# A change to a kernel

A Trainium2 kernel in raw Bass. Each change is traced through the code before it is run; then its result is given, and at the end why.

## The inputs

From the reference program:

~~~python
kernel_name = 'mk_recurrent_d1_jaxref_r2_96d178'
~~~

The reference program's inputs, by name, type and shape:

~~~text
L0_attn_x: float32 [8, 1024, 512]
L0_attn_local_qkv_w: float32 [512, 384]
L0_attn_sparse_qkv_w: float32 [512, 384]
L0_attn_memory_bank: float32 [64, 128]
L0_attn_memory_proj_w: float32 [512, 128]
L0_attn_mem_out_w: float32 [256, 128]
L0_attn_mem_out_b: float32 [128]
L0_attn_pred_in_w: float32 [512, 128]
L0_attn_pred_in_b: float32 [128]
L0_attn_pred1_w: float32 [128, 256]
L0_attn_pred1_b: float32 [256]
L0_attn_pred2_w: float32 [256, 128]
L0_attn_pred2_b: float32 [128]
L0_attn_warboss_w: float32 [512, 512]
L0_attn_warboss_b: float32 [512]
L0_ffn_w1: float32 [512, 2048]
L0_ffn_b1: float32 [2048]
L0_ffn_w2: float32 [2048, 512]
L0_ffn_b2: float32 [512]
~~~

## The kernel

This version passes the check below. Parts that the changes do not touch are left out, as marked.

~~~python
from contextlib import ExitStack
from dataclasses import dataclass
import concourse.bass as bass
from concourse import mybir
F32 = mybir.dt.float32
F32R = mybir.dt.float32r
I32 = mybir.dt.int32
ALU = mybir.AluOpType
ACT = mybir.ActivationFunctionType
AX_X = mybir.AxisListType.X
P = 128
B, S, D = 8, 1024, 512
HD, MEM = 128, 64
WIDTH = 2048
KT = D // P
HALF = 512
TILES = S // P
HTILES = HALF // P
# ... lines 19 to 22 left out
STEPS = 2 + (2 * ROUNDS - 1) + (2 * ROUNDS_S - 1) + 2
SCALE = HD ** -0.5
EPS = 1e-5
LOWEST, HIGHEST = -3.0e38, 3.0e38
RSQRT_SEED = float(0x5F3759DF)
NEWTON = 3
# ... lines 29 to 38 stand in the diff
T_QL, T_QS, T_MEM, T_PRED = range(4)
def jobs(n):
    return FIRST_JOBS if n == 0 else JOBS
ORDER = [(n, name) for n in range(HALVES) for name in jobs(n) if n < LAST or name[:2] != "tr"]
PLACE = {job: KT + i for i, job in enumerate(ORDER)}
OF_PLACE = {p: job for job, p in PLACE.items()}
def product(nc, out, w_hi, w_lo, x_hi, x_lo, first, last):
    nc.tensor.matmul(out, w_hi, x_hi, start=first, stop=False)
    nc.tensor.matmul(out, w_hi, x_lo, start=False, stop=False)
    return nc.tensor.matmul(out, w_lo, x_hi, start=False, stop=last)
def build(nc, x, w, out):
    xnT_d = nc.dram_tensor("xnT_scratch", [2 * B, P, KT, 2, HALF], F32)
    kv_d = nc.dram_tensor("kv_scratch", [B, P, 8, 2, HALF], F32)
    tile_d = nc.dram_tensor("tile_scratch", [B * TILES, P, 2, 4, P], F32)
    ffn_d = nc.dram_tensor("ffn_scratch", [CH, P, 2, 2, D], F32)
    with ExitStack() as outer:
        def sb(name, shape, dt):
            return outer.enter_context(nc.sbuf_tensor(name, shape, dt))
        def sem(name):
            return outer.enter_context(nc.semaphore(name))
        ident = sb("ident", [P, P], F32)
        ww_hi = sb("ww_hi", [P, KT, D], F32R)
        with nc.sbuf_tensor("ww_raw", [P, KT, D], F32) as ww_raw:
            pass
        ww_lo = sb("ww_lo", [P, KT, D], F32R)
        b2, half_bias, small = sb("b2", [P, D], F32), sb("half_bias", [P, D], F32), sb("small", [P, P], F32)
        ranks = sb("ranks", [P, 2 * P], F32)
        xnT, ks, kl = (sb("xnT", [P, 2, KT, 2, HALF], F32R), sb("ks", [P, 2, 2, HALF], F32R),
                       sb("kl", [P, 2, 2, HALF], F32R))
# ... lines 68 to 70 left out
        shared = Shared(
            ident=ident, ww_hi=ww_hi, ww_lo=ww_lo, ww_raw=ww_raw, b2=b2, half_bias=half_bias, small=small, ranks=ranks,
            xnT=xnT, ks=ks, kl=kl, tl0=tl0, tl1=tl1, w10=w10,
            ffn=ffn, w11=sb("w1_1", [P, 2, D], F32R), w12=None, w20=sb("w2_0", [P, 2, D], F32R), early=sb("early", [P, 4, S], F32),
            scores=outer.enter_context(nc.psum_tensor("scores", [P, S], F32)),
            kv_st=sem("kv_st"), bank_read=sem("bank_read"), tiles_st=sem("tiles_st"),
# ... lines 77 to 81 left out
        first = stage1(nc, outer, x, w, xnT_d, kv_d, tile_d, ffn_d, shared)
# ... lines 83 to 174 left out
HI, LOW = 0, 1
W1, W2 = 0, 1
def stage1(nc, outer, x, w, xnT_d, kv_d, tile_d, ffn_d, shared):
    ident, ww_hi, ww_lo = shared.ident, shared.ww_hi, shared.ww_lo
    b2, half_bias, b1 = shared.b2, shared.half_bias, shared.small[:, 0:CH]
    xnT = shared.xnT
    scores = shared.scores
    kv_st, tiles_st = shared.kv_st, shared.tiles_st
    XP, PIN, WT = range(3)
    LO = ["xp", "pin", "gelu", "wt"]
# ... lines 185 to 191 stand in the diff
        def sb(name, shape, dt):
            return ctx.enter_context(nc.sbuf_tensor(name, shape, dt))
        def sem(name):
# ... lines 195 to 202 stand in the diff
        bm = sb("bm", [P, P], F32)
        bm_hi = sb("bm_hi", [P, P], F32R)
        bm_lo = sb("bm_lo", [P, P], F32R)
        xin = shared.early[:, 0:2, :].rearrange("p a (t d) -> p (a t) d", d=D)
        xn = shared.early[:, 2:4, :].rearrange("p a (t d) -> p (a t) d", d=D)
# ... lines 208 to 224 left out
        shared.w12 = sb("w1_2", [P, 2, D], F32R)
        kth, nms, mxl, nml, sums, inv = shared.scalars()
        ps = ctx.enter_context(nc.psum_tensor("ps1", [P, BANKS, 512], F32))
        mp_in = sem("mp_in")
        w_in = [sem(f"w_in{k}") for k in range(KT)]
# ... lines 230 to 232 left out
        rows_in = sem("rows_in")
        ffn_in = sem("ffn_in")
        ffn_h = sem("ffn_h")
# ... lines 236 to 241 stand in the diff
        w_split = sem("w_split")
        sm_split = sem("sm_split")
        bkT_ps = sem("bkT_ps")
# ... lines 245 to 256 left out
        job_done = sem("job_done")
        bank_read = shared.bank_read
# ... lines 259 to 263 left out
        inv_ready = sem("inv_ready")
        wn_ready = sem("wn_ready")
        wn_step = sem("wn_step")
        xnT_st = sem("xnT_st")
# ... lines 268 to 274 stand in the diff
        def lo(n, name):
            return n * len(LO) + LO.index(name) + 1
        def first(n):
            return n == 0
        def sync(sp):
# ... lines 280 to 284 left out
            for k in range(KT):
# ... lines 286 to 307 left out
            def load_ffn(chunk):
                raw = ffn[:, :, LOW, :].bitcast(F32)
# ... lines 310 to 315 left out
            def first_tile():
                sp.wait_ge(kv_st, 32 * (LAST - 2))
                sp.wait_ge(tiles_st, 16 * (LAST - 2))
                sp.dma_start(shared.tl0[:, :, :, :].bitcast(F32).rearrange("p i s n -> p (i s n)"),
                             tile_d[0, :, :, :, :].rearrange("p i s n -> p (i s n)")).then_inc(shared.tl0_first, 16)
                sp.dma_start(shared.ks[:, :, :, :].bitcast(F32).rearrange("p u s n -> p (u s n)"),
                             kv_d[0, :, U_KS:U_KS + 2, :, :].rearrange("p u s n -> p (u s n)"))\
                    .then_inc(shared.ks_first, 16)
            def first_local():
                sp.dma_start(shared.kl[:, :, :, :].bitcast(F32).rearrange("p u s n -> p (u s n)"),
# ... lines 326 to 332 stand in the diff
                sp.dma_start(shared.tl1[:, :, :, :].bitcast(F32).rearrange("p i s n -> p (i s n)"),
                             tile_d[1, :, :, :, :].rearrange("p i s n -> p (i s n)")).then_inc(shared.tl1_first, 16)
                sp.dma_start(shared.w10[:, :, :].bitcast(F32).rearrange("p s n -> p (s n)"),
                             ffn_d[0, :, W1, :, :].rearrange("p s n -> p (s n)")).then_inc(shared.w10_first, 16)
# ... lines 337 to 343 left out
            def steps(b):
                for hh in range(2):
                    n = 2 * b + hh
                    def load_half():
                        sp.wait_ge(xn_ready, n + 2)
                        sp.dma_start(xin[:, :, :],
                                     x[bass.ds(b + 1, 1), hh * HALF:(hh + 1) * HALF, :]
                                     .rearrange("a (t p) d -> p (a t) d", p=P)).then_inc(x_in, 16)
                    if n < LAST - 1:
                        load_half()
                    if n == LAST:
                        first_slot()
                    sp.wait_ge(xlo_ready, KT * (n + 1))
                    sp.dma_start(xnT_d[bass.ds(n, 1), :, :, :, :].rearrange("a p k s n -> p (a k s) n"),
                                 xnT[:, hh, :, :, :].bitcast(F32).rearrange("p k s n -> p (k s) n")).then_inc(xnT_st, 16)
                    def store_kv(first_slot):
                        own = slice(first_slot, first_slot + 2)
                        sp.dma_start(kv_d[bass.ds(b, 1), :, :, :, :]
                                     .rearrange("a p (u h) s n -> p (a u) h (s n)", h=2)[:, own, hh, :],
                                     kv_out[:, own, :, :].bitcast(F32).rearrange("p u s n -> p u (s n)")).then_inc(kv_st, 16)
                    if n == LAST - 2:
                        first_tile()
                    if n == LAST - 1:
                        first_local()
                    def store_ffn():
                        sp.wait_ge(ffn_l, n + 1)
                        sp.dma_start(ffn_d[bass.ds(n, 1), :, :, :, :].rearrange("a p i s n -> p (a i s n)"),
# ... lines 371 to 377 stand in the diff
                        sp.dma_start(tile_d[bass.ds(n * HTILES, HTILES), :, :, :, :]
                                     .rearrange("t p i s n -> p t (i s n)"),
                                     tiles_out[:, :, :, :, :].bitcast(F32).rearrange("p t i s n -> p t (i s n)"))\
                            .then_inc(tiles_st, 16)
                    if first(n):
# ... lines 383 to 385 left out
                    if n < LAST:
                        load_ffn(n + 1)
                    else:
# ... lines 389 to 395 stand in the diff
            sp.wait_ge(xnT_st, 16 * 2 * B)
        def gpsimd(pool):
            pool.memset(sm[MEM:P, 6, :], 0.0).then_inc(consts, 1)
            pool.wait_ge(consts, 1)
            pool.memset(ident[:, :], 0.0).then_inc(consts, 1)
            pool.wait_ge(consts, 2)
            pool.affine_select(out=ident[:, :], in_=ident[:, :], compare_op=ALU.not_equal, fill=1.0,
                               base=0, pattern=[[-1, P]], channel_multiplier=1).then_inc(consts, 1)
            def left(value, hi, ready):
                pool.tensor_tensor(value, value.bitcast(F32), hi.bitcast(F32), ALU.subtract).then_inc(ready, 1)
            def steps(b):
# ... lines 407 to 421 stand in the diff
                            pool.wait_ge(ffn_h, n + 1)
                            left(ffn[:, :, LOW, :], ffn[:, :, HI, :], ffn_l)
            for b in range(B):
                steps(b)
        def scalar(act):
            def weights(k):
                act.wait_ge(w_in[k], 32)
# ... lines 429 to 435 stand in the diff
            nc.scalar.activation(wp_hi[:, :, 0:2 * P], wp[:, :, 0:2 * P], ACT.Copy).then_inc(w_h, 1)
            for k in (0, 1):
                weights(k)
            for k in range(KT):
# ... lines 440 to 443 left out
            def steps(b):
                for hh in range(2):
                    n = 2 * b + hh
                    for name in jobs(n):
                        if (n, name) not in PLACE:
                            continue
                        src = ps[:, bank(n, name), :]
                        act.wait_ge(job_done, done(n, name))
                        if name == "mp":
                            last = nc.scalar.activation(act_hi[:, XP, :], src, ACT.Copy)
                        elif name == "pi":
                            last = nc.scalar.activation(act_hi[:, PIN, :], src, ACT.Identity, bias=b_pi[:, :])
                        elif name == "wt":
                            last = nc.scalar.activation(act_hi[:, WT, :], src, ACT.Copy)
                        elif name == "ms":
# ... lines 459 to 462 left out
                        elif name in ("p1a", "p1b"):
                            c = int(name == "p1b")
                            last = nc.scalar.activation(gelu[:, c, :], src, ACT.Gelu, bias=b_p1[:, c:c + 1])
                        elif name in ("ql", "qs", "p2", "mo"):
                            if name == "ql":
                                if first(n):
# ... lines 469 to 472 left out
                            slot = {"ql": T_QL, "qs": T_QS, "p2": T_PRED, "mo": T_MEM}[name]
                            value = tiles_out[:, :, LOW, slot, :].bitcast(F32)
                            high = tiles_out[:, :, HI, slot, :]
                            src = src.rearrange("p (t n) -> p t n", n=P)
                            if name in ("p2", "mo"):
                                bias = b_p2 if name == "p2" else b_mo
                                nc.scalar.activation(value, src, ACT.Identity, bias=bias[:, :])
                                last = nc.scalar.activation(high, src, ACT.Identity, bias=bias[:, :])
                            else:
                                nc.scalar.activation(value, src, ACT.Copy)
                                last = nc.scalar.activation(high, src, ACT.Copy)
                        elif name in ("kl", "ks"):
                            if name == "kl":
                                if not first(n):
# ... lines 487 to 499 stand in the diff
                                act.wait_ge(xlo_ready, KT * (n + 1))
                                if not first(n):
                                    act.wait_ge(xnT_st, 16 * n)
                            last = nc.scalar.activation(xnT[:, 1 - hh, k, HI, :], src, ACT.Copy)
                        last.then_inc(bank_read, 1)
                        if (n, name) == (0, "mp"):
                            act.wait_ge(bkT_ps, 1)
                            for j in range(2):
                                nc.scalar.activation(bkT[:, j, :], scores[:, 0:MEM], ACT.Copy)
                                last = nc.scalar.activation(bkT_s[:, 0, j, :], scores[:, 0:MEM], ACT.Copy)
                            last.then_inc(bkT_out, 1)
                        if (n, name) == (0, "ms"):
                            act.wait_ge(bm_ps, 1)
                            nc.scalar.activation(bm[:, :], scores[:, 0:P], ACT.Copy)
                            nc.scalar.activation(bm_hi[:, :], scores[:, 0:P], ACT.Copy).then_inc(bm_out, 1)
                        if name == MIXING_BEHIND and n in MIXING_AT:
                            k = MIXING_AT.index(n)
                            act.wait_ge(ww_in, 16)
                            nc.scalar.activation(ww_hi[:, k, :], shared.ww_raw[:, k, :], ACT.Copy).then_inc(ww_h, 1)
                        if (n, name) == (LAST - 1, "qs"):
                            act.wait_ge(shared.ss_done, 1)
                            nc.scalar.activation(shared.sc(), scores[:, :], ACT.Copy, scale=SCALE)\
                                .then_inc(shared.sc_ready, 1)
                        if (n, name) == (LAST, "pi"):
# ... lines 524 to 529 left out
                        if (n, name) == (LAST, "mo"):
                            act.wait_ge(shared.invl_ready, 1)
                            nc.scalar.activation(shared.prob(0), shared.prob(0), ACT.Copy, scale=inv[:, 0:1])\
# ... lines 533 to 539 left out
        def vector(dve):
            def subtract(out, value, hi):
                return nc.vector.tensor_tensor(out, value, hi.bitcast(F32), ALU.subtract)
            def layer_norm_parts(n):
# ... lines 544 to 552 left out
                for t in range(HTILES):
                    if first(n):
# ... lines 555 to 561 left out
                link(nc.vector.tensor_scalar(var[:, :], mv[:, :, 1], EPS, None, ALU.add))
                link(nc.vector.tensor_scalar(rstd[:, :].bitcast(I32), var[:, :].bitcast(I32),
                                             -0.5, RSQRT_SEED, ALU.mult, ALU.add))
                link(nc.vector.tensor_scalar(var[:, :], var[:, :], -0.5, None, ALU.mult))
                for _ in range(NEWTON):
                    link(nc.vector.tensor_tensor(nt[:, :], rstd[:, :], rstd[:, :], ALU.mult))
                    link(nc.vector.tensor_tensor(nt[:, :], nt[:, :], var[:, :], ALU.mult))
                    link(nc.vector.scalar_tensor_tensor(out=rstd[:, :], in0=nt[:, :], scalar=1.5, in1=rstd[:, :],
                                                        op0=ALU.add, op1=ALU.mult))
                yield
                for t in range(HTILES):
                    last = nc.vector.tensor_scalar(xn[:, t, :], xin[:, t, :], mv[:, t, 0:1],
                                                   rstd[:, t:t + 1], ALU.subtract, ALU.mult)
                    if first(n) and t < HTILES - 1:
# ... lines 576 to 581 left out
            nc.vector.tensor_tensor(bm_lo[MEM:P, :], ident[MEM:P, :], ident[MEM:P, :], ALU.subtract)
            layer_norm(0)
            parts = {0: layer_norm_parts(1)}
            dve.wait_ge(w_h, 1)
# ... lines 586 to 592 stand in the diff
                subtract(wp_lo[:, :, c], wp[:, :, c], wp_hi[:, :, c]).then_inc(w_split, 1)
            dve.wait_ge(w_h, 1 + KT)
            low_weights(QL, 1)
            low_weights(QS, 1)
            def small_weights():
# ... lines 598 to 601 left out
                subtract(sm_lo[:, :, :], sm[:, 0:6, :], sm_hi[:, :, :]).then_inc(sm_split, 1)
            top_l, top_s, ranked = shared.top_l(), shared.top_s(), shared.ranked()
            larger, smaller, step = shared.larger(), shared.smaller(), shared.step
            def first_search():
                done = [1]
                def count(ins):
                    ins.then_inc(step, 1)
                    done[0] += 1
                    return done[0]
# ... lines 611 to 616 left out
                for r in range(ROUNDS):
                    own = slice(8 * r, 8 * r + 8)
                    dve.wait_ge(step, l_step)
                    l_step = count(nc.vector.max(top_l[:, own], larger[:, :]))
                    if r < ROUNDS_S:
                        own_s = slice(1 + 8 * r, 9 + 8 * r)
# ... lines 623 to 643 left out
            def steps(b):
                for hh in range(2):
                    n = 2 * b + hh
                    dve.wait_ge(bank_read, done(n, "mp"))
                    subtract(act_lo[:, XP, :], ps[:, bank(n, "mp"), :], act_hi[:, XP, :]).then_inc(lo_ready, 1)
                    if first(n):
                        dve.wait_ge(bkT_out, 1)
                        subtract(bkT_s[:, 1, :, :], bkT[:, :, :], bkT_s[:, 0, :, :]).then_inc(bkT_split, 1)
# ... lines 652 to 654 left out
                    dve.wait_ge(bank_read, done(n, "pi"))
                    nc.vector.scalar_tensor_tensor(out=act_lo[:, PIN, :], in0=ps[:, bank(n, "pi"), :],
                                                   scalar=b_pi[:, :], in1=act_hi[:, PIN, :].bitcast(F32),
                                                   op0=ALU.add, op1=ALU.subtract).then_inc(lo_ready, 1)
# ... lines 659 to 668 left out
                    dve.wait_ge(job_done, done(n, "ms"))
# ... lines 670 to 681 left out
                    dve.wait_ge(bank_read, done(n, "ms"))
# ... lines 683 to 692 left out
                    if first(n):
                        dve.wait_ge(bm_out, 1)
                        subtract(bm_lo[0:MEM, :], bm[0:MEM, :], bm_hi[0:MEM, :]).then_inc(bm_split, 1)
# ... lines 696 to 698 left out
                    dve.wait_ge(bank_read, done(n, "p1b"))
                    nc.vector.tensor_copy(gelu_hi[:, :, :], gelu[:, :, :]).then_inc(ghi_ready, 1)
                    dve.wait_ge(ghi_ready, n + 1)
                    subtract(gelu_lo[:, :, :], gelu[:, :, :], gelu_hi[:, :, :]).then_inc(lo_ready, 1)
                    if n >= LAST - 1:
                        next(rounds)
                    dve.wait_ge(bank_read, done(n, "wt"))
                    subtract(act_hi[MEM:P, WT, :], ps[MEM:P, bank(n, "wt"), :], act_hi[MEM:P, WT, :]).then_inc(lo_ready, 1)
                    if n == LAST - 1:
                        next(rounds)
                    if n == LAST:
# ... lines 710 to 712 left out
                    for k in range(KT):
                        dve.wait_ge(bank_read, done(n, f"tr{k}"))
                        subtract(xnT[:, 1 - hh, k, LOW, :], ps[:, bank(n, f"tr{k}"), :],
                                 xnT[:, 1 - hh, k, HI, :]).then_inc(xlo_ready, 1)
                    if first(n):
                        dve.wait_ge(rows_in, 16 * 2)
                        nc.vector.tensor_scalar(half_bias[:, :], half_bias[:, :], 0.5, None, ALU.mult)
                    if n < LAST - 1:
                        layer_norm(n + 2)
                    if n in MIXING_AT:
                        k = MIXING_AT.index(n)
                        dve.wait_ge(ww_h, k + 1)
                        subtract(ww_lo[:, k, :], shared.ww_raw[:, k, :], ww_hi[:, k, :])
                    if n == LAST - 1:
# ... lines 727 to 730 left out
        def tensor(pe):
            def transposes(k, bk):
                for t in range(HTILES):
                    last = nc.tensor.transpose(ps[:, bk, t * P:(t + 1) * P], xn[:, t, k * P:(k + 1) * P],
                                               ident[:, :])
                return last
            pe.wait_ge(consts, CONSTS)
# ... lines 738 to 744 stand in the diff
                else:
                    pe.wait_ge(xn_ready, 1)
                for k in range(KT):
                    last = first_transposes(t, k)
                    if t == HTILES - 1:
                        last.then_inc(job_done, 1)
            def first_projections():
                dst = [ps[:, bank(0, name), :] for name in ("mp", "pi")]
                for k in range(KT):
                    pe.wait_ge(bank_read, k + 1)
                    if k == 0:
                        pe.wait_ge(w_first, 1)
                    for d, m in zip(dst, (MP, PI)):
                        c = slice(m * P, (m + 1) * P)
                        nc.tensor.matmul(d, wp_hi[:, k, c], xnT[:, 0, k, HI, :], start=k == 0, stop=False)
                        nc.tensor.matmul(d, wp_lo[:, k, c], xnT[:, 0, k, HI, :], start=False, stop=False)
                for d, m in zip(dst, (MP, PI)):
                    c = slice(m * P, (m + 1) * P)
                    for k in range(KT):
                        pe.wait_ge(xlo_ready, k + 1)
                        last = nc.tensor.matmul(d, wp_hi[:, k, c], xnT[:, 0, k, LOW, :], start=False, stop=k == KT - 1)
                    last.then_inc(job_done, 1)
                    if m == MP:
                        pe.wait_ge(sm_in, 16 * SM_LOADS)
                        nc.tensor.transpose(scores[:, 0:MEM], sm[0:MEM, 6, :], ident[0:MEM, 0:MEM]).then_inc(bkT_ps, 1)
            def bank_projection():
                pe.wait_ge(bkT_split, 1)
                pe.wait_ge(sm_split, 2)
                product(nc, scores[:, 0:P], bkT_s[:, 0, :, :], bkT_s[:, 1, :, :], sm_hi[:, 1, :],
                        sm_lo[:, 1, :], True, True).then_inc(bm_ps, 1)
            def first_scores(slot, keys, ready):
# ... lines 776 to 780 left out
            def steps(b):
                for hh in range(2):
                    n = 2 * b + hh
                    for name in jobs(n):
# ... lines 785 to 787 left out
                        dst = ps[:, bk, :]
                        free = bank_free(n, name)
                        if free is not None:
                            pe.wait_ge(bank_read, free)
# ... lines 792 to 794 left out
                            elif previous[:2] == "tr":
                                pe.wait_ge(xlo_ready, KT * (before + 1) + int(previous[2]) + 1)
                        columns = {"mp": MP, "pi": PI, "ql": QL, "qs": QS, "kl": KL, "ks": KS}
                        if name in columns:
                            c = slice(columns[name] * P, (columns[name] + 1) * P)
                            if first(n) and name in ("ql", "qs", "kl", "ks"):
                                pe.wait_ge(w_split, ("ql", "qs", "kl", "ks").index(name) + 1)
                            for k in range(KT):
                                if name == "mp":
                                    pe.wait_ge(xlo_ready, KT * n + k + 1)
                                last = product(nc, dst, wp_hi[:, k, c], wp_lo[:, k, c], xnT[:, hh, k, HI, :],
                                               xnT[:, hh, k, LOW, :], k == 0, k == KT - 1)
                        elif name == "ms":
                            pe.wait_ge(lo_ready, lo(n, "xp"))
                            if first(n):
                                pe.wait_ge(bkT_split, 1)
                            for t in range(HTILES):
                                c = slice(t * P, (t + 1) * P)
                                nc.tensor.matmul(dst[:, 2 * t * MEM:2 * (t + 1) * MEM], act_hi[:, XP, c],
                                                 bkT_s[:, :, 0, :], start=True, stop=False)
                                last = nc.tensor.matmul(dst[:, 2 * t * MEM:(2 * t + 1) * MEM], act_lo[:, XP, c],
                                                        bkT_s[:, 0, 0, :], start=False, stop=True)
                        elif name in ("p1a", "p1b"):
                            c = 2 + int(name == "p1b")
                            pe.wait_ge(lo_ready, lo(n, "pin"))
                            if first(n):
                                pe.wait_ge(sm_split, 2)
                            last = product(nc, dst, sm_hi[:, c, :], sm_lo[:, c, :], act_hi[:, PIN, :],
                                           act_lo[:, PIN, :], True, True)
                        elif name == "wt":
                            pe.wait_ge(wn_ready, n + 1)
                            for t in range(HTILES):
                                last = nc.tensor.transpose(ps[:, bk, t * P:(t + 1) * P], we[:, t, :, :],
                                                           ident[:, :])
                        elif name == "p2":
                            pe.wait_ge(lo_ready, lo(n, "gelu"))
                            for c in range(2):
                                last = product(nc, dst, sm_hi[:, 4 + c, :], sm_lo[:, 4 + c, :],
                                               gelu_hi[:, c, :], gelu_lo[:, c, :], c == 0, c == 1)
                        elif name == "mo":
                            pe.wait_ge(lo_ready, lo(n, "wt"))
                            if first(n):
                                pe.wait_ge(bm_split, 1)
                            product(nc, dst, sm_hi[:, 0, :], sm_lo[:, 0, :], act_hi[:, XP, :],
# ... lines 839 to 855 stand in the diff
                            last = transposes(int(name[2]), bk)
                        last.then_inc(job_done, 1)
                        if (n, name) == (0, "ms"):
                            bank_projection()
                        if (n, name) == (LAST - 1, "qs"):
                            pe.wait_ge(shared.tl0_first, 16)
                            pe.wait_ge(shared.ks_first, 16)
                            first_scores(T_QS, shared.ks, shared.ss_done)
                        if (n, name) == (LAST, "pi"):
                            pe.wait_ge(shared.kl_first, 16)
                            pe.wait_ge(shared.sc_ready, 1)
                            first_scores(T_QL, shared.kl, shared.sl_done)
# ... lines 868 to 871 left out
def stage2(nc, outer, x, xnT_d, kv_d, tile_d, ffn_d, shared, out):
    ident, ww_hi, ww_lo = shared.ident, shared.ww_hi, shared.ww_lo
    b2, half_bias, b1 = shared.b2, shared.half_bias, shared.small[:, 0:CH]
    xnT = shared.xnT
# ... lines 876 to 881 left out
    with ExitStack() as ctx:
        def sb(name, shape, dt):
            return ctx.enter_context(nc.sbuf_tensor(name, shape, dt))
        def sem(name):
            return outer.enter_context(nc.semaphore(name))
# ... lines 887 to 908 left out
        hid = ctx.enter_context(nc.psum_tensor("hid", [P, HALF], F32))
# ... lines 910 to 914 left out
        xnT_in = [[sem(f"xnT_in{j}{k}") for k in range(KT)] for j in range(2)]
# ... lines 916 to 959 left out
        def sync(sp):
# ... lines 961 to 1007 left out
            def slot(m):
# ... lines 1009 to 1065 left out
        def scalar(act):
            def sparse_scores(m, parity):
# ... lines 1068 to 1070 left out
                nc.scalar.activation(sc[parity], scores[:, :], ACT.Copy, scale=SCALE).then_inc(sc_ready, 1)
            def chunk(C, c):
# ... lines 1073 to 1078 left out
                src = o if C == 1 else hid
                nc.scalar.activation(h32[:, c % 2, :], src[:, :], ACT.Relu, bias=bias)
                nc.scalar.activation(h_of(C, c)[0], src[:, :], ACT.Relu, bias=bias).then_inc(h_h, 1)
# ... lines 1082 to 1094 left out
            def head_out(g, head):
                act.wait_ge(pv_done, g + 1)
                act.wait_ge(pT_l, 4 * g + 4)
                nc.scalar.activation(head_raw(), o[:, :], ACT.Copy).then_inc(at_h, 1)
# ... lines 1099 to 1104 left out
            def sparse_probabilities(m, own):
                act.wait_ge(invs_ready, m + 1)
                nc.scalar.activation(prob[own], prob[own], ACT.Copy, scale=inv[:, 1:2]).then_inc(ps_ready, 1)
# ... lines 1108 to 1119 left out
            def slot(m):
                T, F = m % TILES, m - 1
# ... lines 1122 to 1168 left out
        def gpsimd(pool):
            def lo(out_, value, hi_, ready):
                return nc.gpsimd.tensor_tensor(out_, value, hi_.bitcast(F32), ALU.subtract).then_inc(ready, 1)
            def chunk(C, c):
                pool.wait_ge(h_h, C + 1)
                high, low = h_of(C, c)
# ... lines 1175 to 1182 left out
            def head_out(g, head):
                pool.wait_ge(at_h, g + 1)
                at, second = head_raw()[:, 0:2 * P], head_raw()[:, 2 * P:4 * P]
                nc.gpsimd.tensor_tensor(at, at, second, ALU.add).then_inc(at_step, 1)
# ... lines 1187 to 1200 left out
            def slot(m):
# ... lines 1202 to 1221 left out
        def vector(dve):
# ... lines 1223 to 1230 left out
            def sums_of_half(h, tiles=range(HTILES)):
                for t in tiles:
# ... lines 1233 to 1238 left out
                    nc.vector.tensor_tensor(gate[:, t, :], acc[:, t, :], b2[:, :], ALU.add).then_inc(sum_ready, 1)
            def gates(m, t):
                dve.wait_ge(tanh_ready, m + 1)
                nc.vector.scalar_tensor_tensor(out=gate[:, t, :], in0=th[:, :], scalar=1.0, in1=gate[:, t, :],
                                               op0=ALU.add, op1=ALU.mult).then_inc(gate_ready, 1)
            def mix(m):
# ... lines 1245 to 1247 left out
                nc.vector.scalar_tensor_tensor(out=mixed_of(m), in0=o[:, :], scalar=0.5, in1=half_bias[:, :],
                                               op0=ALU.mult, op1=ALU.add).then_inc(mix_ready, 1)
# ... lines 1250 to 1257 left out
            def search(m, T):
                done = [1 + STEPS * T]
# ... lines 1260 to 1306 left out
            def slot(m):
                T = m % TILES
# ... lines 1309 to 1314 left out
            for m in range(1, SLOTS):
                slot(m)
# ... lines 1317 to 1319 left out
            def last_tile(t):
# ... lines 1321 to 1326 left out
                nc.vector.scalar_tensor_tensor(out=gate[:, t, :], in0=last_tanh(t), scalar=1.0, in1=mixed_of(m),
                                               op0=ALU.add, op1=ALU.mult).then_inc(gate_ready, 1)
# ... lines 1329 to 1333 left out
                nc.vector.tensor_tensor(gate[:, t, :], gate[:, t, :], residual_of(m), ALU.add).then_inc(fin_last, 1)
            last_tile(0)
            mix(SLOTS - 1)
            last_tile(1)
            last_tile(2)
            last_tile(3)
        def tensor(pe):
# ... lines 1341 to 1351 stand in the diff
                else:
                    pe.wait_ge(w1_in[r], 16 * (C // W1_RING) - (16 if r == 0 else 0))
                weights = shared.w12[:, :, :] if C == 2 else w1[r]
# ... lines 1355 to 1357 left out
                for k in range(KT):
                    if c % CH == 0 and h > 0:
                        pe.wait_ge(xnT_in[parity][k], 8 * (h - parity) + 16 * parity)
                    n = slice(k * P, (k + 1) * P)
                    last = product(nc, to[:, :], weights[:, HI, n], weights[:, LOW, n],
                                   xnT[:, parity, k, HI, :], xnT[:, parity, k, LOW, :], k == 0, k == KT - 1)
                last.then_inc(f1_done, 1)
            def f2(C, c, h, tiles=range(HTILES)):
# ... lines 1366 to 1372 left out
                for t in tiles:
                    if start and not known_first(C, 1):
                        pe.wait_ge(sum_ready, HTILES * (h - 1) + t + 1)
                    high, low = h_of(C, c)
                    last = product(nc, acc[:, t, :], high[:, t * P:(t + 1) * P], low[:, t * P:(t + 1) * P],
                                   w2[r][:, HI, :], w2[r][:, LOW, :], start, c % CH == CH - 1)
                    if t == HTILES - 1:
                        last.then_inc(f2_done, 1)
                    elif c % CH == CH - 1:
                        last.then_inc(ffn_done, 1)
            def head_scores(r, slot, unit, done):
# ... lines 1384 to 1387 left out
                last.then_inc(done, 1)
# ... lines 1389 to 1425 left out
            def slot(m):
# ... lines 1427 to 1538 left out
~~~

## The check

Each version is built for the chip and then run in the instruction-level simulator with its race detector on. The run must end, and the outputs must be finite and agree with the reference within bounds. A version can fail by a data race, a semaphore race, a deadlock, NaN or inf, wrong values, a read of memory that it has not written, or a refusal by the build. The simulator fills memory that was never written with NaN and refuses most reads of bytes that still belong to an earlier tile. The race detector takes semaphore waits and drains, with what follows from them, as order. Queue order serves between TensorE's matmuls and transposes, except in the row-tile case below; on another engine it does not order a compute instruction's write after an earlier compute instruction's read, whatever the distance. It also counts as data races, when nothing orders them, two engines on one PSUM bank and 32-partition quadrant, reads included; two matmuls from different row tiles of one tiling mode into one bank and quadrant; and two Pool instructions in which different Q7 cores both read or both write the same 16 partitions, the cores being counted from each operand's start partition. A wait on an engine's compute instruction covers its earlier compute instructions. Most reads of SBUF or PSUM bytes last written under another tensor's name are refused, padding included.

## Change 1, to the kernel above

~~~diff
--- before.py
+++ after.py
@@ -29,10 +29,12 @@
 WARM = 60
 MP, PI, QL, QS, KL, KS, VL, VS = range(8)
 JOBS = ["mp", "pi", "ql", "ms", "p1a", "p1b", "qs", "kl", "wt", "ks", "p2",
-        "tr0", "tr1", "tr2", "tr3", "mo", "v01", "v23"]
-FIRST_JOBS = ["mp", "pi", "ql", "ms", "p1a", "p1b", "qs", "kl", "ks", "v01", "wt", "tr0", "p2", "tr1", "mo", "tr2",
-              "tr3", "v23"]
+        "tr0", "tr1", "tr2", "tr3", "mo", "v0", "v1", "v2", "v3"]
+VALUES = ["v0", "v1", "v2", "v3"]
+FIRST_JOBS = ["mp", "pi", "ql", "ms", "p1a", "p1b", "qs", "kl", "ks", "v0", "v1", "wt", "tr0", "p2", "tr1", "mo",
+              "tr2", "tr3", "v2", "v3"]
 BANKS = 6
+BANK_SHIFT = 4
 HALVES = 2 * B
 LAST = HALVES - 1
 U_KS, U_KL, U_VL, U_VS = 0, 2, 4, 6
@@ -185,7 +187,7 @@
     LOW_OF = {"mp": "xp", "pi": "pin", "wt": "wt"}
     KV_SLOT = {"ks": 0, "kl": 1}
     SM_LOADS, BIAS_LOADS = 4, 5
-    MIXING_AT, MIXING_BEHIND = (2, 3, 4, 5), "v23"
+    MIXING_AT, MIXING_BEHIND = (2, 3, 4, 5), "v3"
     FFN_AT = {True: "ks", False: "qs"}
     CONSTS = 3
     with ExitStack() as ctx:
@@ -195,8 +197,8 @@
             return outer.enter_context(nc.semaphore(name))
         kv_out = sb("kv_out", [P, 4, 2, HALF], F32R)
         tiles_out = sb("tiles_out", [P, HTILES, 2, 4, P], F32R)
-        wp_hi = sb("wp_hi", [P, KT, 8 * P], F32R)
-        wp_lo = sb("wp_lo", [P, KT, 8 * P], F32R)
+        wp_s = sb("wp_s", [P, 2, KT, 8 * P], F32R)
+        wp_hi, wp_lo = wp_s[:, HI, :, :], wp_s[:, LOW, :, :]
         sm_hi = sb("sm_hi", [P, 6, P], F32R)
         sm_lo = sb("sm_lo", [P, 6, P], F32R)
         bkT_s = sb("bkT_s", [P, 2, 2, MEM], F32R)
@@ -236,6 +238,7 @@
         ffn_l = sem("ffn_l")
         ffn_st = sem("ffn_st")
         kv_l = sem("kv1_l")
+        v_step = sem("v_step")
         tiles_l = sem("tiles_l")
         consts = sem("consts")
         w_h = sem("w_h")
@@ -268,7 +271,7 @@
         def done(n, name):
             return PLACE[n, name] + 1
         def bank(n, name):
-            return PLACE[n, name] % BANKS
+            return (PLACE[n, name] + BANK_SHIFT) % BANKS
         def bank_free(n, name):
             p = PLACE[n, name]
             return p - BANKS + 1 if p >= BANKS else None
@@ -326,7 +329,7 @@
                              kv_d[0, :, U_KL:U_KL + 2, :, :].rearrange("p u s n -> p (u s n)"))\
                     .then_inc(shared.kl_first, 16)
             def first_slot():
-                sp.wait_ge(job_done, done(LAST - 1, "v23"))
+                sp.wait_ge(job_done, done(LAST - 1, "v3"))
                 sp.wait_ge(xnT_st, 16 * LAST)
                 sp.dma_start(xnT[:, 0, :, :, :].bitcast(F32).rearrange("p k s n -> p (k s n)"),
                              xnT_d[0, :, :, :, :].rearrange("p k s n -> p (k s n)")).then_inc(shared.xnT_first, 16)
@@ -371,7 +374,7 @@
                                      ffn[:, :, :, :].bitcast(F32).rearrange("p i s n -> p (i s n)")).then_inc(ffn_st, 16)
                     if not first(n):
                         store_ffn()
-                    sp.wait_ge(kv_l, 4 * n + 2)
+                    sp.wait_ge(kv_l, 6 * n + (4 if first(n) else 2))
                     store_kv(0)
                     def store_tiles():
                         sp.wait_ge(tiles_l, 4 * n + 4)
@@ -389,7 +392,7 @@
                         first_ffn()
                     if not first(n):
                         store_tiles()
-                    sp.wait_ge(kv_l, 4 * n + 4)
+                    sp.wait_ge(kv_l, 6 * n + 6)
                     store_kv(2)
             for b in range(B):
                 steps(b)
@@ -407,15 +410,22 @@
                 for hh in range(2):
                     n = 2 * b + hh
                     slots = {"ql": T_QL, "qs": T_QS, "kl": "kl", "ks": "ks", "p2": T_PRED, "mo": T_MEM,
-                             "v01": 0, "v23": 1}
+                             "v0": 0, "v1": 1, "v2": 2, "v3": 3}
                     for name in (name for name in jobs(n) if name in slots):
                         slot = slots[name]
                         pool.wait_ge(bank_read, done(n, name))
                         if name in ("kl", "ks"):
                             left(kv_out[:, KV_SLOT[name], LOW, :], kv_out[:, KV_SLOT[name], HI, :], kv_l)
-                        elif name in ("v01", "v23"):
-                            c = slice(2 * P * slot, 2 * P * (slot + 1))
-                            left(kv_out[:, 2:4, LOW, c], kv_out[:, 2:4, HI, c], kv_l)
+                        elif name in VALUES:
+                            c = slice(P * slot, P * (slot + 1))
+                            high, low = kv_out[:, 2:4, HI, c], kv_out[:, 2:4, LOW, c]
+                            done_steps = 2 * (HTILES * n + slot)
+                            nc.gpsimd.tensor_tensor(low.bitcast(F32), high.bitcast(F32), low.bitcast(F32), ALU.add)\
+                                .then_inc(v_step, 1)
+                            pool.wait_ge(v_step, done_steps + 1)
+                            nc.gpsimd.tensor_copy(high, low.bitcast(F32)).then_inc(v_step, 1)
+                            pool.wait_ge(v_step, done_steps + 2)
+                            left(low, high, kv_l)
                         else:
                             left(tiles_out[:, :, LOW, slot, :], tiles_out[:, :, HI, slot, :], tiles_l)
                         if name == FFN_AT[first(n)]:
@@ -429,7 +439,7 @@
                 nc.scalar.activation(wp_hi[:, k, 2 * P:8 * P], wp[:, k, 2 * P:8 * P], ACT.Copy).then_inc(w_h, 1)
             def tokens(k):
                 act.wait_ge(job_done, k + 1)
-                nc.scalar.activation(xnT[:, 0, k, HI, :], ps[:, k, :], ACT.Copy).then_inc(bank_read, 1)
+                nc.scalar.activation(xnT[:, 0, k, HI, :], ps[:, (k + BANK_SHIFT) % BANKS, :], ACT.Copy).then_inc(bank_read, 1)
             for t in (1, 3):
                 act.dma_start(xin[:, t, :], x[0, t * P:(t + 1) * P, :]).then_inc(x0_in[t], 16)
             act.wait_ge(mp_in, 32)
@@ -487,13 +497,10 @@
                                     act.wait_ge(kv_st, 32 * n)
                             nc.scalar.activation(kv_out[:, KV_SLOT[name], LOW, :].bitcast(F32), src, ACT.Copy)
                             last = nc.scalar.activation(kv_out[:, KV_SLOT[name], HI, :], src, ACT.Copy)
-                        elif name in ("v01", "v23"):
-                            c = slice(2 * P * int(name == "v23"), 2 * P * int(name == "v23") + 2 * P)
-                            src = src.rearrange("p (t h n) -> p t h n", t=2, h=2)
-                            nc.scalar.activation(kv_out[:, 2:4, LOW, c].bitcast(F32)
-                                                 .rearrange("p h (t n) -> p t h n", n=P), src, ACT.Copy)
-                            last = nc.scalar.activation(kv_out[:, 2:4, HI, c]
-                                                        .rearrange("p h (t n) -> p t h n", n=P), src, ACT.Copy)
+                        elif name in VALUES:
+                            c = slice(P * int(name[1]), P * int(name[1]) + P)
+                            last = nc.scalar.activation(kv_out[:, 2:4, :, c].bitcast(F32),
+                                                        src.rearrange("p (s h n) -> p h s n", s=2, h=2), ACT.Copy)
                         else:
                             k = int(name[2])
                             if k == 0:
@@ -586,7 +593,7 @@
             subtract(wp_lo[:, :, 0:2 * P], wp[:, :, 0:2 * P], wp_hi[:, :, 0:2 * P]).then_inc(w_first, 1)
             for k in range(KT):
                 dve.wait_ge(bank_read, k + 1)
-                subtract(xnT[:, 0, k, LOW, :], ps[:, k, :], xnT[:, 0, k, HI, :])\
+                subtract(xnT[:, 0, k, LOW, :], ps[:, (k + BANK_SHIFT) % BANKS, :], xnT[:, 0, k, HI, :])\
                     .then_inc(xlo_ready, 1)
             def low_weights(m, size):
                 c = slice(m * P, (m + size) * P)
@@ -738,7 +745,7 @@
             for _ in range(WARM):
                 nc.tensor.transpose(scores[:, 0:P], ident[:, :], ident[:, :])
             def first_transposes(t, k):
-                return nc.tensor.transpose(ps[:, k, t * P:(t + 1) * P], xn[:, t, k * P:(k + 1) * P], ident[:, :])
+                return nc.tensor.transpose(ps[:, (k + BANK_SHIFT) % BANKS, t * P:(t + 1) * P], xn[:, t, k * P:(k + 1) * P], ident[:, :])
             for t in range(HTILES):
                 if t < HTILES - 1:
                     pe.wait_ge(tile_ready, t + 1)
@@ -839,17 +846,16 @@
                                     act_lo[:, XP, :], True, False)
                             nc.tensor.matmul(dst, bm_hi[:, :], act_hi[:, WT, :], start=False, stop=False)
                             last = nc.tensor.matmul(dst, bm_lo[:, :], act_hi[:, WT, :], start=False, stop=True)
-                        elif name in ("v01", "v23"):
+                        elif name in VALUES:
                             v = slice(VL * P, (VS + 1) * P)
                             if first(n):
                                 pe.wait_ge(w_split, 5)
-                            for tt in range(2):
-                                t = 2 * int(name == "v23") + tt
-                                c = slice(t * P, (t + 1) * P)
-                                for k in range(KT):
-                                    last = product(nc, dst[:, tt * 2 * P:(tt + 1) * 2 * P], xnT[:, hh, k, HI, c],
-                                                   xnT[:, hh, k, LOW, c], wp_hi[:, k, v], wp_lo[:, k, v],
-                                                   k == 0, k == KT - 1)
+                            c = slice(P * int(name[1]), P * int(name[1]) + P)
+                            for k in range(KT):
+                                nc.tensor.matmul(dst, xnT[:, hh, k, HI, c], wp_s[:, :, k, v], start=k == 0, stop=False)
+                            for k in range(KT):
+                                last = nc.tensor.matmul(dst[:, 0:2 * P], xnT[:, hh, k, LOW, c], wp_hi[:, k, v],
+                                                        start=False, stop=k == KT - 1)
                         else:
                             if name == "tr0":
                                 pe.wait_ge(xn_ready, n + 2)
@@ -1341,11 +1347,11 @@
             def f1(C, c, h):
                 r, parity = c % W1_RING, (c // CH) % 2
                 if C == 0:
-                    pe.wait_ge(shared.bank_read, PLACE[LAST, "wt"] + 1)
+                    pe.wait_ge(shared.bank_read, PLACE[LAST, "p2"] + 1)
                     pe.wait_ge(shared.w10_first, 16)
                     pe.wait_ge(shared.xnT_first, 16)
                 elif C == 1:
-                    pe.wait_ge(shared.bank_read, PLACE[LAST, "ks"] + 1)
+                    pe.wait_ge(shared.bank_read, PLACE[LAST, "mo"] + 1)
                     pe.wait_ge(shared.w11_first, 16)
                 elif C == 2:
                     pe.wait_ge(shared.w12_first, 16)
~~~

### Trace

1. The diff in order.
 - Job lists: `v01`, `v23` become `v0`..`v3`; `VALUES` and `BANK_SHIFT = 4` are new. Each half has 20 jobs.
 - `MIXING_BEHIND` becomes `"v3"`.
 - `wp_hi`, `wp_lo` become views of one tensor `wp_s`.
 - New semaphore `v_step`.
 - `bank()` adds the shift; the token readers and first transposes in ACT, DVE and PE use the same shift.
 - `first_slot` waits for `v3` of LAST-1.
 - `kv_l` waits become `6 * n + (4 or 2)` and `6 * n + 6`.
 - Pool does add, copy and subtract per value job.
 - ACT makes one copy per value job, both planes.
 - PE makes four N=512 matmuls and four N=256 matmuls per value job.
 - `f1` waits on `p2` and `mo` in place of `wt` and `ks`.

2. Places and banks. Half 0: mp 4, pi 5, ql 6, ms 7, p1a 8, p1b 9, qs 10, kl 11, ks 12, v0 13, v1 14, wt 15, tr0 16, p2 17, tr1 18, mo 19, tr2 20, tr3 21, v2 22, v3 23. Tokens are places 0..3, banks 4, 5, 0, 1; mp gets (4+4)%6 = 2 and pi 3. Is a token bank reused too early? ql at place 6 takes bank 4, waits `bank_read` for 1, and PE has already waited for every `xlo_ready` up to 4 in `first_projections`. All three token sites use `(k + BANK_SHIFT) % BANKS`, so the shift is consistent.

3. Does a later job overwrite a bank that DVE still reads? PE looks six places back. In half 0, qs(10) follows mp, kl(11) follows pi, tr3(21) follows wt, v2(22) follows tr0, and place 24 follows tr1. The printed tail `previous[:2] == "tr"` gives the `xlo_ready` wait, and `LOW_OF` names mp, pi and wt. Half 1: mp 24, wt 32, tr0 35, tr3 38, mo 39, v0 40, v1 41, v3 43. Here tr3(38) follows wt, v1(41) follows tr0, v3(43) follows tr2, and mp of half 2 (44) follows tr3. The head of this lookup (lines 792 to 794) is left out; it goes by name and place, and both stay valid. `"v0"[:2]` is not `"tr"`, and ACT alone reads the value banks, so `bank_read` covers them.

4. Can that make a cycle? tr3 at 21 waits for the low part of wt at 15; DVE does wt before any tr. v2 at 22 waits for DVE's tr0, whose ACT copy precedes v2 in ACT's order. ms to v0 keeps distance six. No cycle.

5. PE's value job. `wp_s[:, :, k, v]` with v = 768:1024 is [P, 2, 256], 512 columns into a 512-column bank, as `bkT_s[:, :, 0, :]` already feeds a flat output in ms. The k = 0 matmul starts the group over the whole bank; k = 1..3 accumulate. The second loop adds `xnT LOW` times `wp_hi` into columns 0:256, whose bits are set. The Trainium skill's PSUM page says a matmul without the first flag adds where the bit is set, so columns 0:256 hold hi·hi + lo·hi and 256:512 hold hi·lo. No other group interleaves in this bank. The sum of the two parts is the old three-product value.

6. Are the weights written? `w_split` 5 follows DVE's subtractions, which followed `w_h` 1 + KT, so both planes of `wp_s` are ready under the name `wp_s`. For later halves the PE wait persists by order. `HI, LOW` are module globals, and slicing a view is what `xin` already does. Bytes: 2·4·1024·4 = 32 KiB, equal to the two former 16 KiB tensors.

7. ACT copy. Source "p (s h n) -> p h s n" with s = 2, h = 2, n = 128 gives [P, 2, 2, 128]; the destination `kv_out[:, 2:4, :, c].bitcast(F32)` has the same shape, three free dims. s = 0 lands in HI, s = 1 in LOW; h = 0 is VL in slot 2, h = 1 is VS in slot 3, matching U_VL = 4 and U_VS = 6. Does it overwrite bytes still being stored? The printed `kv_st, 32 * n` wait at kl precedes the values on ACT, and both stores of the previous half count 32 together.

8. Pool chain. For (n, slot): `done_steps = 2 * (4n + slot)`. At n = 0, v0: add makes 1, wait 1, copy makes 2, wait 2, subtract. v3: 6, then 7 and 8. n = 1, v0: 8, then 9, 10. n = 15, v3: 126, then 127, 128. Is each read-after-write and write-after-read on Pool ordered? The copy writes `high` after the add read it, with a wait; the subtract writes `low` after the copy read it, with a wait. The add is elementwise in place on identical patterns. The next slot has other columns. All operands are SBUF, and every core stays in its own partitions. Result: low = total − round(total), high = the F32R copy, equal to the old pair. Only Pool increments `v_step`.

9. `kv_l`. Per half: kl, ks, four values, total 6. `store_kv(0)` needs kl and ks: 6n + 2 suffices, since jobs put both ahead of v0. For n = 0 the wait is 4, which also asks for v0 and v1. Can that hang? In half 0 Pool passes kl, ks, the `ffn_h` wait, then v0 and v1. `load_ffn(n + 1)` stands after this wait, so chunk 0 must be loaded earlier; that call falls in left-out lines, but the loop issues only chunk n + 1, so chunk 0 comes from before it. v0 and v1 come before tr0 on PE, and their banks are freed by ms and p1a. No SP work behind the wait is seen to feed them. `store_kv(2)` waits for 6n + 6, all values.

10. Crossing to stage 2. LAST starts at 4 + 300 = 304: mp bank 2, pi 3, ql 4, ms 5, p1a 0, p1b 1, qs 2, kl 3, wt 4, ks 5, p2 0, mo 1, v0..v3 banks 2..5. The old start was 274, with wt in bank 0 and ks in bank 1. New waits p2 and mo name the last users of banks 0 and 1, both read by ACT only. Banks 2..5 then belong to the accumulators: `f2` needs `h_h`, whose ACT instructions queue behind all of stage 1's ACT copies, so v0..v3 reads are covered. Some of its waits are left out.

11. `first_slot`: `job_done` at `v3` of LAST-1 covers the last PE reads of `xnT[:, 0]`; DVE's and ACT's writes of that half came before.

12. Weighed up: the riskiest new accesses are Pool's in-place rewrite of `kv_out`, closed by the `v_step` waits and `sp.wait_ge(kv_l, 6 * n + 6)`, and stage 2's reuse of banks 0 and 1, closed by the p2 and mo waits. No fault follows from the printed lines; the remaining doubt lies in left-out lines. The forecast is a pass.

Verdict before the run: it passes the check (chance of passing: 84 in 100).

### Result

The version passed the check.

## Why change 1 passed

A near version failed with a data race:

~~~text
PsumBankConflict: PSUM bank conflict (core 0): Activation READ(ps1) and the earlier PE WRITE(hid) both use PSUM bank 2, partitions 0-31, and nothing orders them: the earlier instruction is PE instruction #2471 and engine Activation is only synchronized with PE instructions through #2452.
Prior Instruction I-19415 :  PE Matmult out=[dt.float32@hid_set:[[512, 128], [1, 512]]] in=[dt.float32r@xnT_set+1536:[[8192, 128], [1, 512]], dt.float32r@w1_0_set+128:[[1024, 128], [1, 128]]] start_tensor_calc=False stop_tensor_calc=False tile_size=(128, 128) tile_position=(0, 0) 
[cut]
~~~

From that version to this one:

~~~diff
--- before.py
+++ after.py
@@ -35,4 +35,5 @@
               "tr2", "tr3", "v2", "v3"]
 BANKS = 6
+BANK_SHIFT = 4
 HALVES = 2 * B
 LAST = HALVES - 1
@@ -271,5 +272,5 @@
             return PLACE[n, name] + 1
         def bank(n, name):
-            return PLACE[n, name] % BANKS
+            return (PLACE[n, name] + BANK_SHIFT) % BANKS
         def bank_free(n, name):
             p = PLACE[n, name]
@@ -439,5 +440,5 @@
             def tokens(k):
                 act.wait_ge(job_done, k + 1)
-                nc.scalar.activation(xnT[:, 0, k, HI, :], ps[:, k, :], ACT.Copy).then_inc(bank_read, 1)
+                nc.scalar.activation(xnT[:, 0, k, HI, :], ps[:, (k + BANK_SHIFT) % BANKS, :], ACT.Copy).then_inc(bank_read, 1)
             for t in (1, 3):
                 act.dma_start(xin[:, t, :], x[0, t * P:(t + 1) * P, :]).then_inc(x0_in[t], 16)
@@ -593,5 +594,5 @@
             for k in range(KT):
                 dve.wait_ge(bank_read, k + 1)
-                subtract(xnT[:, 0, k, LOW, :], ps[:, k, :], xnT[:, 0, k, HI, :])\
+                subtract(xnT[:, 0, k, LOW, :], ps[:, (k + BANK_SHIFT) % BANKS, :], xnT[:, 0, k, HI, :])\
                     .then_inc(xlo_ready, 1)
             def low_weights(m, size):
@@ -745,5 +746,5 @@
                 nc.tensor.transpose(scores[:, 0:P], ident[:, :], ident[:, :])
             def first_transposes(t, k):
-                return nc.tensor.transpose(ps[:, k, t * P:(t + 1) * P], xn[:, t, k * P:(k + 1) * P], ident[:, :])
+                return nc.tensor.transpose(ps[:, (k + BANK_SHIFT) % BANKS, t * P:(t + 1) * P], xn[:, t, k * P:(k + 1) * P], ident[:, :])
             for t in range(HTILES):
                 if t < HTILES - 1:
@@ -1347,9 +1348,9 @@
                 r, parity = c % W1_RING, (c // CH) % 2
                 if C == 0:
-                    pe.wait_ge(shared.bank_read, PLACE[LAST, "wt"] + 1)
+                    pe.wait_ge(shared.bank_read, PLACE[LAST, "p2"] + 1)
                     pe.wait_ge(shared.w10_first, 16)
                     pe.wait_ge(shared.xnT_first, 16)
                 elif C == 1:
-                    pe.wait_ge(shared.bank_read, PLACE[LAST, "ks"] + 1)
+                    pe.wait_ge(shared.bank_read, PLACE[LAST, "mo"] + 1)
                     pe.wait_ge(shared.w11_first, 16)
                 elif C == 2:
~~~

The likeliest break is the handover from stage 1 to stage 2 in PSUM. Twenty jobs a half put LAST at place 304. With `(PLACE[n, name] + BANK_SHIFT) % BANKS`, p2 (314) is in `ps` bank 0, mo (315) in bank 1, and v0..v3 (316 to 319) in banks 2 to 5. So p2 and mo are the last jobs of banks 0 and 1. `pe.wait_ge(shared.bank_read, PLACE[LAST, "p2"] + 1)` and the same line for mo hold the first stage 2 matmuls into these banks until ScalarE has read them.

The near version has no shift and waits on wt and ks. There wt (312) is in bank 0, but v2 (318) uses bank 0 again, and v3 (319) bank 1. Its message names `hid` on PSUM bank 2: a matmul with `w1_0` and `xnT` offset 1536, which is k = 1, LOW, parity 0, so `f1` at C == 0. The Activation read of `ps1` that it meets is likely v2's copy, which a wait on wt does not cover.

The rule is the check's: two engines on one bank and 32-partition quadrant need an order, reads included. The Trainium skill's PSUM page makes this a hardware error. The passing kernel with 18 jobs was safe because wt (282) and ks (283) were the last in banks 0 and 1.

The trace in hindsight. The forecast was right. Step 10 decided it: it recounted LAST from 304, placed p2 and mo in banks 0 and 1 and found them the last users there. One slip changed nothing: step 1's "Each half has 20 jobs" is wrong for LAST, which `ORDER` leaves without tr0 to tr3, so it has 16, as step 10 lists them. It did not work out that the unshifted banks would put v2 and v3 behind the old waits, which the near run shows for `ps` bank 0.

Step 10 rested on left-out lines for the accumulators in banks 2 to 5 and for `f2`'s need of `h_h`; steps 3, 6 and 9 did so for the `previous` lookup, the fifth `w_split` increment and the loading of chunk 0. The pass settles these in the simulator only; a chip was not run. The near message confirms that `hid` shares PSUM bank 2 with `ps1`.

To carry over. When a change alters the number of jobs in a rotation over PSUM banks, recompute the last jobs' banks and check that each handover wait covers the last reader of the bank about to be rewritten.
